# A change to a kernel

A Trainium2 kernel in raw Bass. Each change is traced through the code before it is run; then its result is given, and at the end why.

## The inputs

From the reference program:

~~~python
kernel_name = 'mk_gnn_resnorm_d2_gnn_r8_44e15b'
~~~

The reference program's inputs, by name, type and shape:

~~~text
x: float32 [6250, 128]
src: int32 [100000]
dst: int32 [100000]
edge_type_8: int32 [100000]
L0_gnn_bases: float32 [3, 4, 128, 128]
L0_gnn_comp: float32 [3, 8, 4]
L0_gnn_root: float32 [3, 128, 128]
L0_gnn_bias: float32 [3, 128]
L0_gnn_bn_weight: float32 [2, 128]
L0_gnn_bn_bias: float32 [2, 128]
L1_gnn_W_in: float32 [128, 64]
L1_gnn_b_in: float32 [64]
L1_gnn_W_out: float32 [64, 128]
L1_gnn_b_out: float32 [128]
~~~

## The kernel

This version passes the check below. Parts that the changes do not touch are left out, as marked.

~~~python
from contextlib import ExitStack
import numpy as np
import concourse.bass as bass
from concourse import mybir
ALU = mybir.AluOpType
ACT = mybir.ActivationFunctionType
F32 = mybir.dt.float32
F16 = mybir.dt.float16
BF16 = mybir.dt.bfloat16
I32 = mybir.dt.int32
N, E, D, H = 6250, 100000, 128, 64
R, BASES, LAYERS, HOPS = 8, 4, 3, 3
EPS = 1e-5
BW = 512
NB = -(-N // BW)
NP = NB * BW
NBLK = -(-N // 128)
NROW = NBLK * 128
LAST = N - (NBLK - 1) * 128
EP, EC = 125, 800
assert EP * EC == E
B = 16
Q = B // 2
NG = E // 256 + NB
NT = 2 * NG
NIT = -(-NT // B)
LAST_B = NT - B * (NIT - 1)
CH = 4
NCH = B // CH
LAST_CH = -(-LAST_B // CH)
NCHUNK = NCH * (NIT - 1) + LAST_CH
NTP = CH * NCHUNK
WB = 4
HI = BW // 128
TH = R * HI
DC = 6
DCOLS = DC * NIT * LAYERS
SB = 8
PB = 4
GROUP = 2 * 128
NODST = 1048576.0
NPAIR = R // 2
CROW = 2 * NBLK
CU = 16
CU2 = CU // 2
BY_ACT = 5
SU = 16
SH = SU // 2
EMPTY = 2048
RUNB = -(-NT // 128)
NSI = EC // SU
CUTS = (36, 43, NSI)
PAIR = 2048
# ... lines 54 to 56 left out
def fills(words):
    parts, at = [], 0
    while at < words:
        p = 128 if words - at >= 256 else (words - at) // 2
        per = min(EMPTY, (words - at) // p // 2 * 2)
        parts.append((at, p, per))
        at += p * per
    return parts
def build(nc, x, src, dst, etype, bases, comp, root, bias, bn_w, bn_b, w_in, b_in, w_out, b_out, out):
    with ExitStack() as ctx:
        def sb(name, shape, dt=F32):
            return ctx.enter_context(nc.sbuf_tensor(name, shape, dt))
        def sem(name):
            return ctx.enter_context(nc.semaphore(name))
        def dram(name, shape, dt=F32):
            return nc.dram_tensor(name, shape, dt).ap()
# ... lines 73 to 77 left out
        inv_sqrt_dram = dram("inv_sqrt", (NROW,))
        xT = sb("xT", [128, NP])
        agg = sb("agg", [128, NP])
        cur = sb("cur", [128, NP])
        bufD = sb("bufD", [128, NP])
        bufE = sb("bufE", [128, NP])
        sel = sb("sel", [128, SB, BW])
        msg = sb("msg", [128, B, D])
        slots = sb("slots", [128, NTP, 2])
# ... lines 87 to 95 left out
        bases_sb = sb("bases_sb", [128, BASES, D])
        comp_sb = sb("comp_sb", [128, LAYERS * R * BASES])
        root_sb = sb("root_sb", [128, LAYERS, D])
        bias_sb = sb("bias_sb", [128, LAYERS])
        bn_sb = sb("bn_sb", [128, 2, LAYERS - 1])
        w_in_sb = sb("w_in_sb", [128, 2 * H])
        w_out_sb = sb("w_out_sb", [2 * H, D])
        b_in_sb = sb("b_in_sb", [2 * H, 1])
        b_out_sb = sb("b_out_sb", [128, 1])
        iota = sb("iota", [128, BW])
        iota_types = sb("iota_types", [128, 3 * TH])
        iota16 = sb("iota16", [128, R * NBLK], F16)
        iota_group = sb("iota_group", [128, NTP // 2])
        ident = sb("ident", [128, 128])
        ident16 = sb("ident16", [128, 128], BF16)
        ones = sb("ones", [128, 128])
        mean_w = sb("mean_w", [128, 128])
        earlier = sb("earlier", [128, 128])
        zeros16 = sb("zeros16", [128, BW], F16)
        eps = sb("eps", [128, 1])
        stage_idx = sb("stage_idx", [128, B], I32)
        stage_addr = sb("stage_addr", [EP, SU], I32)
        stage_pay = sb("stage_pay", [EP, SU, 2])
        hist = sb("hist", [EP, NB + 1])
        small = sb("small", [128, 8, 16])
        small_i = sb("small_i", [128, 2, 16], I32)
        group_f = sb("group_f", [128, NTP // 2])
        stats = sb("stats", [128, NB, 6])
        moments = sb("moments", [128, 2])
        affine = sb("affine", [128, 4])
        def part(buf, at, cols, rows=EP, dt=F32):
            v = buf[0:rows, at:at + cols]
            return v if dt is F32 else v.bitcast(dt)
        src_i = part(bufD, 0, EC, dt=I32)
        dst_i = part(bufD, EC, EC, dt=I32)
        type_i = part(bufD, 2 * EC, EC, dt=I32)
        bucket_i = part(bufD, 3 * EC, EC, dt=I32)
        block_i = part(bufD, 4 * EC, EC, dt=I32)
        type_block = part(bufD, 5 * EC, EC)
        dst_low = part(bufD, 6 * EC, EC)
        bucket_f = part(bufD, 7 * EC, EC)
        inv_f = part(bufD, 0, R * NBLK, rows=128)
        rest_f = part(bufD, 512, 512, rows=CROW)
        inv_parts = part(bufD, 1024, 768, rows=CROW, dt=BF16).rearrange("p (a n) -> p a n", a=3)
        src_block = part(bufD, 4 * EC, DCOLS)
        src_low = part(bufD, 4 * EC + DCOLS, DCOLS)
        AT = 4 * EC + 2 * DCOLS
        DHOT = NBLK + 1 + 128
        degree_hot = part(bufD, AT, DC * DHOT // 2, dt=F16).rearrange("p (u n) -> p u n", u=DC)
        AT += DC * DHOT // 2
        deg_f = part(bufD, AT, 128, rows=NBLK)
        deg_r = part(bufD, AT + 128, 128, rows=NBLK)
        deg_out = part(bufD, AT + 256, 128, rows=NBLK)
        late_runs = bufD[:, 0:RUNB * 256].rearrange("p (j e w) -> p j e w", j=RUNB, w=2)
        in_bucket = part(bufE, 0, EC)
        running = part(bufE, EC, EC)
        position = part(bufE, 2 * EC, EC)
        term = part(bufE, 3 * EC, EC)
        HOT = R * NBLK + 128
        hot = part(bufE, 0, CU * HOT // 2, dt=F16).rearrange("p (u n) -> p u n", u=CU)
        away = part(bufE, CU * HOT // 2, CU * 64, dt=F16).rearrange("p (u n) -> p u n", u=CU)
        inv_count = bufE[0:3 * TH, 0:NB * 64].bitcast(BF16)
        inv_count_from = bufE[0:3 * TH, 0:PAIR // 2 + 64].bitcast(BF16)
        AT = NB * 64
# ... lines 160 to 170 left out
        rows = cur[:, 0:NROW].rearrange("p (b d) -> p b d", d=D)
        staging = sel[:, :, :].rearrange("p s n -> p (s n)")
        table_stage = staging.rearrange("p (s n) -> p s n", s=4)
        hop_stage = staging.rearrange("p (s n) -> p s n", s=8)
        empty = staging[:, 0:EMPTY].rearrange("p (t w) -> p t w", w=2)
        runs = msg[:, :, :].rearrange("p b d -> p (b d)")[:, 0:RUNB * 256].rearrange("p (j e w) -> p j e w", j=RUNB, w=2)
        psum = ctx.enter_context(nc.psum_tensor("psum", [128, 8, 512], F32))
# ... lines 178 to 180 left out
        empty_set, empty_out = sem("empty_set"), sem("empty_out")
        x_turned, x_kept = sem("x_turned"), sem("x_kept")
        hist_ready, base_ready = sem("hist_ready"), sem("base_ready")
        places_ready = sem("places_ready")
        placing = {k: sem(f"placing_{k}") for k in ("dst", "src")}
        rows_ready, rows_out = sem("rows_ready"), sem("rows_out")
        plan_ready, moved = sem("plan_ready"), sem("moved")
        dst_rank, rank_step = sem("dst_rank"), sem("rank_step")
        dst_placed, runs_in, runs_turned = sem("dst_placed"), sem("runs_in"), sem("runs_turned")
        degree_ready, degrees = sem("degree_ready"), sem("degrees")
        hot_ready, counted = sem("hot_ready"), sem("counted")
        keys_ready, away_ready, low_ready = sem("keys_ready"), sem("away_ready"), sem("low_ready")
        inv_found, inv_turned = sem("inv_found"), sem("inv_turned")
        inv_ready, inv_out, deg_ready, root_ready = sem("inv_ready"), sem("inv_out"), sem("deg_ready"), sem("root_ready")
        deg_done, deg_out_s, inv_clear, inv_in = sem("deg_done"), sem("deg_out_s"), sem("inv_clear"), sem("inv_in")
        scale_clear, scale_in = sem("scale_clear"), sem("scale_in")
        written = {k: [sem(f"written_{k}{h}") for h in range(2)] for k in ("dst", "src")}
        slots_ready = sem("slots_ready")
        weights_ready = sem("weights_ready")
        table_mm, table_act, table_dve = sem("table_mm"), sem("table_act"), sem("table_dve")
        table_out = [sem(f"table_out{s}") for s in range(4)]
        tables_used = sem("tables_used")
        root_mm, root_kept = sem("root_mm"), sem("root_kept")
        staged = sem("staged")
        gathered = [sem(f"gathered{b}") for b in range(B)]
        sel_ready, summed, added = sem("sel_ready"), sem("summed"), sem("added")
        hot_types, types_turned, types_kept, weight_rows, norms = sem("hot_types"), sem("types_turned"), sem("types_kept"), sem("weight_rows"), sem("norms")
        var_ready, std_ready, affine_ready, act_layer = sem("var_ready"), sem("std_ready"), sem("affine_ready"), sem("act_layer")
        ln_in, ln_mean, ln_centred, ln_square = sem("ln_in"), sem("ln_mean"), sem("ln_centred"), sem("ln_square")
        ln_var, ln_std, ln_out = sem("ln_var"), sem("ln_std"), sem("ln_out")
        squares_used, first_kept = sem("squares_used"), sem("first_kept")
        proj_mm, proj_kept, hop_scaled = sem("proj_mm"), sem("proj_kept"), sem("hop_scaled")
        hop_turned, hop_kept = sem("hop_turned"), sem("hop_kept")
        hop_out = [sem(f"hop_out{s}") for s in range(8)]
        agg_clear = sem("agg_clear")
        out_mm, out_biased = sem("out_mm"), sem("out_biased")
        out_turned, out_kept = sem("out_turned"), sem("out_kept")
        stored = sem("stored")
        passed = sem("passed")
        chunk = [slice(c * BW, (c + 1) * BW) for c in range(NB)]
        live = [slice(c * BW, min((c + 1) * BW, N)) for c in range(NB)]
        NXT = -(-NBLK // 4)
        HB = 7
        assert NBLK % HB == 0
        NHB = NBLK // HB
        CONVS = LAYERS + HOPS
        CONSTANTS = 14
        EMPTIES = ((edge_rows[E:2 * E, :], 2 * E), (placed["src"], 256 * NT), (placed["dst"], 2 * (128 * NT + E)))
        EMPTY_OUT = 16 * sum(len(fills(words)) for _, words in EMPTIES)
        PARAMS = 8 + LAYERS + 2 * (LAYERS - 1)
        blocks_of = [range(4 * m, min(4 * m + 4, NBLK)) for m in range(NXT)]
        def tiles(k, i, b=0):
            return NT * k + B * i + b
        def groups_of(k, i, q=0):
            return NG * k + Q * i + q
        def chunks(k, i, c=0):
            return NCHUNK * k + NCH * i + c
        def gathers(k, i, b):
            return 16 * ((NIT if b < LAST_B else NIT - 1) * k + i + 1)
        def turn_loop(engine, turn):
            with engine.Fori(0, NIT - 1) as i:
                turn(i, B)
            turn(NIT - 1, LAST_B)
        def apart(engine):
            engine.sem_inc(passed, 1)
        block = ctx.enter_context(nc.Block())
        @block.sync
        def _(sp):
            sp.dma_start(bases_sb[:, :, :], bases[0].rearrange("b i o -> i b o")).then_inc(bases_in, 16)
            sp.dma_start(comp_sb[:, :], comp.rearrange("(a l) r b -> a (l r b)", a=1).to_broadcast([128, LAYERS * R * BASES])).then_inc(bases_in, 16)
            sp.dma_start(dst_i, dst.rearrange("(p c) -> p c", p=EP)).then_inc(edges_in, 16)
            sp.dma_start(type_i, etype.rearrange("(p c) -> p c", p=EP)).then_inc(edges_in, 16)
# ... lines 253 to 263 left out
            for layer in range(LAYERS):
                sp.dma_start(bias_sb[:, layer:layer + 1], bias[layer].rearrange("(o a) -> o a", a=1)).then_inc(params_in, 16)
            for layer in range(LAYERS - 1):
                sp.dma_start(bn_sb[:, 0, layer:layer + 1], bn_w[layer].rearrange("(o a) -> o a", a=1)).then_inc(params_in, 16)
                sp.dma_start(bn_sb[:, 1, layer:layer + 1], bn_b[layer].rearrange("(o a) -> o a", a=1)).then_inc(params_in, 16)
            for half in range(2):
                here = slice(half * H, (half + 1) * H)
                sp.dma_start(w_in_sb[:, here], w_in).then_inc(params_in, 16)
                sp.dma_start(w_out_sb[here, :], w_out).then_inc(params_in, 16)
                sp.dma_start(b_in_sb[here, :], b_in.rearrange("(p a) -> p a", a=1)).then_inc(params_in, 16)
            sp.dma_start(b_out_sb[:, :], b_out.rearrange("(p a) -> p a", a=1)).then_inc(params_in, 16)
            def table(layer):
                for nb in range(NBLK):
                    n = NBLK * layer + nb
                    sp.wait_ge(table_act, n + 1)
                    if layer:
                        sp.wait_ge(table_dve, NBLK * (layer - 1) + nb + 1)
                    sp.dma_start(msg_table[nb * 128 * R:(nb + 1) * 128 * R, :].rearrange("(p r) d -> p (r d)", r=R),
                                 table_stage[:, n % 4, :]).then_inc(table_out[n % 4], 16)
            def load_runs(k, runs):
                for j in range(RUNB):
                    p = min(128, NT - j * 128)
                    sp.dma_start(runs[0:p, j, :, :].rearrange("p e w -> p (e w)"),
                                 placed[k][j * 128 * 128:(j * 128 + p) * 128, :].rearrange("(p e) w -> p (e w)", p=p)).then_inc(runs_in, 16)
# ... lines 288 to 308 left out
            for h in range(HI):
                sp.dma_start(inv_count[h:3 * TH:HI, 0:full * 128].rearrange("p (b n) -> p b n", n=128),
                             by_type[:, 0:full * BW].rearrange("a (b n) -> a b n", n=BW)[:, :, h * 128:(h + 1) * 128]).then_inc(inv_in, 16)
            sp.dma_start(inv_count[0:3 * TH:HI, full * 128:(full + 1) * 128], by_type[:, full * BW:NROW]).then_inc(inv_in, 16)
            for layer in range(1, LAYERS):
                sp.wait_ge(weights_ready, layer)
# ... lines 315 to 323 left out
            def load_scale():
                sp.dma_start(bufE[0:H, 0:NROW], inv_sqrt_dram.rearrange("(a n) -> a n", a=1).to_broadcast([H, NROW])).then_inc(scale_in, 16)
            load_scale()
            for hop in range(HOPS):
# ... lines 328 to 346 left out
        def _(pool):
            g = nc.gpsimd
            g.memset(empty[:, :, 0], 0.0).then_inc(empty_set, 1)
            g.memset(empty[:, :, 1], NODST).then_inc(empty_set, 1)
            g.memset(ones[:, :], 1.0).then_inc(constants, 1)
            g.memset(ident[:, :], 0.0).then_inc(constants, 1)
            g.memset(ident16[:, :], 0.0).then_inc(constants, 1)
            g.memset(zeros16[:, :], 0.0).then_inc(constants, 1)
            g.memset(eps[:, :], EPS).then_inc(constants, 1)
            g.memset(mean_w[:, :], 1.0 / D).then_inc(constants, 1)
            g.iota(iota[:, :], [[1, BW]], base=0, channel_multiplier=0, allow_small_or_imprecise_dtypes=True).then_inc(constants, 1)
            g.iota(iota16[:, :], [[1, R * NBLK]], base=0, channel_multiplier=0, allow_small_or_imprecise_dtypes=True).then_inc(constants, 1)
            g.iota(iota_group[:, :], [[1, NTP // 2]], base=0, channel_multiplier=0, allow_small_or_imprecise_dtypes=True).then_inc(constants, 1)
            g.iota(iota_types[:, :], [[0, 3], [1, TH]], base=0, channel_multiplier=0, allow_small_or_imprecise_dtypes=True).then_inc(constants, 1)
            pool.wait_ge(constants, 10)
            for m in (ident, ident16):
# ... lines 363 to 367 left out
            def place(k, first, last):
                def turn(i, peeled=False):
                    for h in range(2):
                        if not peeled:
                            pool.wait_ge(written[k][h], 16 * SH * i)
                        here = slice(h * SH, (h + 1) * SH)
                        g.tensor_copy(stage_addr[:, here], address[k][:, bass.ds(SU * i + h * SH, SH)]).then_inc(placing[k], 1)
                        g.tensor_copy(stage_pay[:, here, :], payload[k][:, bass.ds(SU * i + h * SH, SH), :]).then_inc(placing[k], 1)
                        pool.wait_ge(placing[k], 4 * i + 2 * h + 2)
                        apart(pool)
                        for c in range(h * SH, (h + 1) * SH):
                            g.indirect_dma_start(out=placed[k][0:128 * NT, :], out_offset=bass.IndirectOffsetOnAxis(ap=stage_addr[:, c:c + 1], axis=0),
                                                 in_=stage_pay[:, c, :], in_offset=None).then_inc(written[k][h], 16)
# ... lines 381 to 385 left out
            def gather(k):
                table, width = (msg_table, D) if k < LAYERS else (hop_table, H)
                def turn(i, n):
                    for b in range(n):
                        if b % CH == 0:
                            pool.wait_ge(staged, chunks(k, i, b // CH) + 1)
                        pool.wait_ge(summed, tiles(k, i, b) + 1)
                        apart(pool)
                        g.indirect_dma_start(out=msg[:, b, 0:width], out_offset=None, in_=table,
                                             in_offset=bass.IndirectOffsetOnAxis(ap=stage_idx[:, b:b + 1], axis=0)).then_inc(gathered[b], 16)
                turn_loop(pool, turn)
            def squares(n):
                for c in range(NB):
                    at = NB * n + c
                    pool.wait_ge(ln_centred, at + 1)
                    if c >= 4:
                        pool.wait_ge(ln_var, at - 3)
                    g.tensor_tensor(sel[:, c % 4, :], agg[:, chunk[c]], agg[:, chunk[c]], ALU.mult).then_inc(ln_square, 1)
            pool.wait_ge(empty_out, EMPTY_OUT)
            pool.wait_ge(places_ready, 1)
# ... lines 406 to 428 left out
        def _(act):
            a = nc.scalar
            def stage(i, c):
                a.copy(stage_idx[:, c * CH:(c + 1) * CH], slots[:, bass.ds(B * i + c * CH, CH), 0]).then_inc(staged, 1)
# ... lines 433 to 440 left out
                def ahead(i, n):
                    for c in range(n):
                        for b in range(c * CH, (c + 1) * CH):
                            act.wait_ge(gathered[b], gathers(k, i, b))
                        stage(i + 1, c)
# ... lines 446 to 448 left out
            def count_low():
                o = R * NBLK
                act.wait_ge(keys_ready, 1)
                def half(i, h, peeled=False):
                    for u in range(CU2 * h, CU2 * h + BY_ACT):
                        last = a.activation(away[:, u, :], iota16[0:EP, 0:128], ACT.Abs, bias=dst_low[:, bass.ds(CU * i + u, 1)], scale=-1.0)
                    last.then_inc(away_ready, 1)
                    act.wait_ge(away_ready, 2 * i + h + 1)
                    if not peeled:
                        act.wait_ge(counted, CU * i + CU2 * h + BY_ACT - CU)
                    a.activation(hot[:, CU2 * h:CU2 * h + BY_ACT, o:o + 128], away[:, CU2 * h:CU2 * h + BY_ACT, :],
                                 ACT.Relu, bias=ones[0:EP, 0:1], scale=-1.0).then_inc(low_ready, 1)
                for h in range(2):
                    half(0, h, peeled=True)
                with act.Fori(1, EC // CU) as i:
                    for h in range(2):
                        half(i, h)
            def keep_types():
                act.sem_inc(types_kept, WB)
                def keep(i, c):
                    act.wait_ge(types_turned, WB + WB * i + c + 1)
                    act.wait_ge(weight_rows, WB * i + c + 1)
                    a.copy(type_rows[:, c, :], psum[0:3 * TH, 4 + c, :]).then_inc(types_kept, 1)
                with act.Fori(0, NCHUNK // WB) as i:
                    for c in range(WB):
                        keep(i, c)
                for c in range(NCHUNK % WB):
                    keep(NCHUNK // WB, c)
            def table(layer):
                for nb in range(NBLK):
                    n = NBLK * layer + nb
                    act.wait_ge(table_mm, n + 1)
                    if n >= 4:
                        act.wait_ge(table_out[n % 4], 16 * (n // 4))
                    if layer == 0:
                        a.copy(table_stage[:, n % 4, 512:1024], psum[:, 2 * (n % 3) + 1, :])
                    a.copy(table_stage[:, n % 4, 0:512], psum[:, 2 * (n % 3), :]).then_inc(table_act, 1)
            def root_part(layer):
                for c in range(NB):
                    act.wait_ge(root_mm, NB * layer + c + 1)
                    a.activation(agg[:, chunk[c]], psum[:, c % 6, :], ACT.Identity, bias=bias_sb[:, layer:layer + 1]).then_inc(root_kept, 1)
            act.wait_ge(params_in, 16 * PARAMS)
            act.wait_ge(constants, CONSTANTS)
            for m in range(NXT):
                act.wait_ge(x_turned, m + 1)
                w = len(blocks_of[m]) * 128 if m < NXT - 1 else LAST
                a.copy(xT[:, m * BW:m * BW + w], psum[:, m % 4, 0:w]).then_inc(x_kept, 1)
            act.wait_ge(empty_out, EMPTY_OUT)
            table(0)
            root_part(0)
            act.wait_ge(rows_ready, 1)
            act.dma_start(edge_rows[0:E, :].rearrange("(p c) w -> p (c w)", p=EP), payload["dst"][:, :, :].rearrange("p c w -> p (c w)")).then_inc(rows_out, 16)
            count_low()
            keep_types()
            for layer in range(LAYERS):
                conv(layer)
                if layer == LAYERS - 1:
                    act.wait_ge(deg_ready, 1)
                    a.activation(deg_r, deg_r, ACT.Sqrt).then_inc(root_ready, 1)
                    break
                act.wait_ge(var_ready, layer + 1)
                a.activation(affine[:, 0:1], moments[:, 1:2], ACT.Sqrt, bias=eps[:, 0:1]).then_inc(std_ready, 1)
                act.wait_ge(affine_ready, layer + 1)
                for c in range(NB):
                    a.activation(cur[:, live[c]], agg[:, live[c]], ACT.Relu, bias=affine[:, 3:4], scale=affine[:, 2:3]).then_inc(act_layer, 1)
                table(layer + 1)
                root_part(layer + 1)
            def deviations(n):
                for c in range(NB):
                    at = NB * n + c
                    act.wait_ge(ln_var, at + 1)
                    if c >= 4:
                        act.wait_ge(ln_out, at - 3)
                    a.activation(sel[:, 4 + c % 4, :], psum[:, 4 + c % 4, :], ACT.Sqrt, bias=eps[:, 0:1]).then_inc(ln_std, 1)
            deviations(0)
            act.wait_ge(deg_out_s, 16)
            for c in range(NB):
                act.wait_ge(proj_mm, c + 1)
                a.activation(cur[0:H, chunk[c]], psum[0:H, c % 4, :], ACT.Identity, bias=b_in_sb[0:H, 0:1]).then_inc(proj_kept, 1)
                a.activation(bufD[H:2 * H, chunk[c]], psum[H:2 * H, c % 4, :], ACT.Identity, bias=b_in_sb[H:2 * H, 0:1]).then_inc(first_kept, 1)
            for hop in range(HOPS):
                for m in range(NHB):
                    act.wait_ge(hop_turned, NHB * hop + m + 1)
                    if hop:
                        act.wait_ge(hop_out[m], 16 * hop)
                    a.copy(hop_stage[:, m, 0:HB * H], psum[:, m, 0:HB * H]).then_inc(hop_kept, 1)
                conv(LAYERS + hop)
            for c in range(NB):
                act.wait_ge(out_mm, c + 1)
                a.activation(cur[:, chunk[c]], psum[:, c % 8, :], ACT.Identity, bias=b_out_sb[:, 0:1], scale=1.0 / (HOPS + 1)).then_inc(out_biased, 1)
            deviations(1)
            for m in range(NXT):
                act.wait_ge(out_turned, m + 1)
                w = len(blocks_of[m]) * D
                a.copy(cur[:, m * BW:m * BW + w], psum[:, m % 4, 0:w]).then_inc(out_kept, 1)
        @block.tensor
        def _(pe):
            t = nc.tensor
            pe.sem_inc(summed, B)
            pe.sem_inc(added, PB)
            pe.sem_inc(types_turned, WB)
            pe.sem_inc(weight_rows, WB)
            pe.sem_inc(degrees, DC)
            pe.wait_ge(constants, CONSTANTS)
            pe.wait_ge(rows_in, 32)
            for m in range(NXT):
                if m >= 4:
                    pe.wait_ge(x_kept, m - 3)
                for j, nb in enumerate(blocks_of[m]):
                    p = 128 if nb < NBLK - 1 else LAST
                    last = t.transpose(psum[:, m % 4, j * 128:j * 128 + p], rows[0:p, nb, :], ident[0:p, 0:p])
                last.then_inc(x_turned, 1)
            def edges_before(n):
                pe.wait_ge(hist_ready, n + 1)
                t.matmul(psum[0:EP, 6, 0:NB], earlier[0:EP, 0:EP], hist[:, 0:NB], start=True, stop=True)
                t.matmul(psum[:, 7, 0:NB + 1], ones[0:EP, :], hist[:, :], start=True, stop=True).then_inc(base_ready, 1)
            def count_types():
                def product(low, high, **flags):
                    return t.matmul(psum[:, 4, 0:R * NBLK], low, high, skip_group_check=True, **flags)
                product(zeros16[0:EP, 0:128], zeros16[0:EP, 0:R * NBLK], start=True, stop=False)
                with pe.Fori(0, EC // CU) as i:
                    for u in range(CU):
# ... lines 571 to 573 left out
                        product(hot[:, u, R * NBLK:R * NBLK + 128], hot[:, u, 0:R * NBLK], start=False, stop=False).then_inc(counted, 1)
                product(zeros16[0:EP, 0:128], zeros16[0:EP, 0:R * NBLK], start=False, stop=True).then_inc(counted, 1)
                pe.wait_ge(inv_found, 1)
                for j in range(NPAIR):
                    last = t.transpose(psum[0:CROW, 5, j * 128:(j + 1) * 128], inv_f[:, j * CROW:(j + 1) * CROW], ident[:, :])
                last.then_inc(inv_turned, 1)
            def edge_weights():
                pe.wait_ge(inv_in, 16 * (HI + 1))
                def turn_types(i, c):
                    pe.wait_ge(hot_types, WB * i + c + 1)
                    pe.wait_ge(types_kept, WB * i + c + 1)
                    for j in range(CH):
                        last = t.matmul(psum[0:3 * TH, 4 + c, j * 128:(j + 1) * 128], type_hot[:, c * CH + j, :],
                                        ident16[:, :], start=True, stop=True)
                    last.then_inc(types_turned, 1)
                def spread_weights(i, c):
                    pair = pe.value_load(bucket_pairs[0:1, bass.ds(WB * i + c, 1)], min_val=0, max_val=PAIR * PAIR - 1)
                    columns = (pair & (PAIR - 1), pair >> (PAIR.bit_length() - 1))
                    pe.wait_ge(types_kept, WB + WB * i + c + 1)
                    pe.wait_ge(norms, WB * i + c + 1)
                    apart(pe)
                    for j in range(CH):
                        last = t.matmul(psum[:, c, j * 128:(j + 1) * 128], type_rows[:, c, j * 128:(j + 1) * 128],
                                        inv_count_from[:, bass.ds(columns[j // 2], 128)], start=True, stop=True)
                    last.then_inc(weight_rows, 1)
                for c in range(WB):
# ... lines 600 to 611 left out
            def turn_runs(n, runs):
                pe.wait_ge(runs_in, 16 * RUNB * (n + 1))
                for w in range(2):
                    for j in range(RUNB):
                        p = min(128, NT - j * 128)
                        last = t.transpose(psum[:, 2 * w + j // 4, j % 4 * 128:j % 4 * 128 + p], runs[0:p, j, :, w], ident[0:p, 0:p])
                last.then_inc(runs_turned, 1)
            def table_blocks(layer, source, first, last_block):
                for nb in range(first, last_block):
                    n = NBLK * layer + nb
                    if nb >= 3:
                        pe.wait_ge(table_act, n - 2)
                        if layer:
                            pe.wait_ge(table_dve, n - 2 - NBLK)
                    if layer:
                        pe.wait_ge(act_layer, NB * (layer - 1) + nb // 4 + 1)
                    for half in range(2):
                        last = t.matmul(psum[:, 2 * (n % 3) + half, :], source[:, nb * 128:(nb + 1) * 128],
                                        weights[:, half * 4:half * 4 + 4, :].rearrange("p r d -> p (r d)"), start=True, stop=True)
                    last.then_inc(table_mm, 1)
            def root_product(layer, source):
                pe.wait_ge(table_act, NBLK * (layer + 1))
                if layer:
                    pe.wait_ge(table_dve, NBLK * layer)
                for c in range(NB):
                    if c >= 6:
                        pe.wait_ge(root_kept, NB * layer + c - 5)
                    t.matmul(psum[:, c % 6, :], root_sb[:, layer, :], source[:, chunk[c]], start=True, stop=True).then_inc(root_mm, 1)
            def degree(block, low, **flags):
                return t.matmul(psum[0:NBLK, 7, 0:128], block, low, skip_group_check=True, **flags)
            def conv(k):
                width = D if k < LAYERS else H
                if k < LAYERS:
                    pe.wait_ge(root_kept, NB * (k + 1))
                def turn(i, n):
                    for b in range(n):
                        pe.wait_ge(sel_ready, tiles(k, i, b) + 1)
                        pe.wait_ge(gathered[b], gathers(k, i, b))
                        if b % 2 == 0:
                            pe.wait_ge(added, groups_of(k, i, b // 2) + 1)
                        t.matmul(psum[0:width, b // 2 % PB, :], msg[:, b, 0:width], sel[:, b % SB, :],
                                 start=b % 2 == 0, stop=b % 2 == 1).then_inc(summed, 1)
                        if k < LAYERS and b < DC:
                            pe.wait_ge(degree_ready, DC * (NIT * k + i) + b + 1)
                            u = degree_hot[:, b, :]
                            degree(u[:, 0:NBLK], u[:, NBLK + 1:NBLK + 129], start=False, stop=False).then_inc(degrees, 1)
                turn_loop(pe, turn)
            def moments_of(n):
                for c in range(NB):
                    at = NB * n + c
                    pe.wait_ge(ln_in, at + 1)
                    if c >= 4:
                        pe.wait_ge(ln_centred, at - 3)
                    t.matmul(psum[:, c % 4, :], mean_w[:, :], agg[:, chunk[c]], start=True, stop=True).then_inc(ln_mean, 1)
                for c in range(NB):
                    at = NB * n + c
                    pe.wait_ge(ln_square, at + 1)
                    if c >= 4:
                        pe.wait_ge(ln_std, at - 3)
                    t.matmul(psum[:, 4 + c % 4, :], mean_w[:, :], sel[:, c % 4, :], start=True, stop=True).then_inc(ln_var, 1)
            pe.wait_ge(x_kept, NXT)
            pe.wait_ge(weights_ready, 1)
            table_blocks(0, xT, 0, NBLK // 3)
            edges_before(0)
            table_blocks(0, xT, NBLK // 3, NBLK)
            edges_before(1)
            root_product(0, xT)
            pe.wait_ge(root_kept, NB)
            count_types()
            turn_runs(0, runs)
            pe.wait_ge(slots_ready, 1)
            edge_weights()
            pe.wait_ge(norms, WB + NCHUNK)
            degree(zeros16[0:EP, 0:NBLK], zeros16[0:EP, 0:128], start=True, stop=False)
            for layer in range(LAYERS):
                conv(layer)
                if layer < LAYERS - 1:
                    pe.wait_ge(weights_ready, layer + 2)
                    table_blocks(layer + 1, cur, 0, NBLK)
                    root_product(layer + 1, cur)
            degree(zeros16[0:EP, 0:NBLK], zeros16[0:EP, 0:128], start=False, stop=True).then_inc(degrees, 1)
            pe.wait_ge(added, PB + groups_of(LAYERS, 0))
            turn_runs(1, late_runs)
            pe.wait_ge(slots_ready, 2)
            moments_of(0)
            for c in range(NB):
                pe.wait_ge(ln_out, c + 1)
                if c >= 4:
                    pe.wait_ge(first_kept, c - 3)
                t.matmul(psum[:, c % 4, :], w_in_sb[:, :], xT[:, chunk[c]], start=True, stop=True).then_inc(proj_mm, 1)
            for hop in range(HOPS):
                for m in range(NHB):
# ... lines 704 to 706 left out
                    for j in range(HB):
                        nb = m * HB + j
                        last = t.transpose(psum[:, m, j * H:(j + 1) * H], cur[0:H, nb * 128:(nb + 1) * 128], ident[0:H, 0:H])
                    last.then_inc(hop_turned, 1)
                pe.wait_ge(hop_kept, NHB * (hop + 1))
                conv(LAYERS + hop)
            for c in range(NB):
                pe.wait_ge(hop_scaled, NB * HOPS + c + 1)
                if c >= 8:
                    pe.wait_ge(out_biased, c - 7)
                t.matmul(psum[:, c % 8, :], w_out_sb[:, :], bufD[:, chunk[c]], start=True, stop=True).then_inc(out_mm, 1)
            pe.wait_ge(out_biased, NB)
            moments_of(1)
            for m in range(NXT):
                pe.wait_ge(ln_out, NB + m + 1)
                if m >= 4:
                    pe.wait_ge(out_kept, m - 3)
                for j, nb in enumerate(blocks_of[m]):
                    last = t.transpose(psum[:, m % 4, j * 128:(j + 1) * 128], xT[:, nb * 128:(nb + 1) * 128], ident[:, :])
                last.then_inc(out_turned, 1)
        @block.vector
        def _(dve):
            v = nc.vector
            steps = [0]
            def link(ins):
                steps[0] += 1
                ins.then_inc(dve_step, 1)
                dve.wait_ge(dve_step, steps[0])
            def make_weights(layer):
# ... lines 736 to 738 left out
                for b in range(BASES):
                    for r in range(R):
                        at = (layer * R + r) * BASES + b
                        factor = comp_sb[:, at:at + 1]
                        if b == 0:
                            last = v.tensor_scalar(weights[:, r, :], bases_sb[:, b, :], factor, None, ALU.mult)
                        else:
                            last = v.scalar_tensor_tensor(out=weights[:, r, :], in0=bases_sb[:, b, :], scalar=factor,
                                                          in1=weights[:, r, :], op0=ALU.mult, op1=ALU.add)
                        if b == BASES - 1 and r == R - 1:
                            last.then_inc(weights_ready, 1)
                        elif r == R - 1 or b == BASES - 1:
                            link(last)
            dve.sem_inc(norms, WB)
            link(v.memset(xT[:, N:NP], 0.0))
            make_weights(0)
            dve.wait_ge(edges_in, 64)
            link(v.memset(hist[:, :], 0.0))
            dve.wait_ge(constants, CONSTANTS)
            whole, shifted = (small_i[:, j, 0:NB] for j in range(2))
            totals, groups, upto, first, base = (small[:, j, 0:NB] for j in range(5))
            def plan_groups(k, n):
                dve.wait_ge(base_ready, n + 1)
# ... lines 762 to 809 left out
            link(v.tensor_copy(payload["dst"][:, :, 1], dst_i))
            v.scalar_tensor_tensor(out=payload["dst"][:, :, 0], in0=src_i, scalar=float(R), in1=type_i, op0=ALU.mult, op1=ALU.add).then_inc(rows_ready, 1)
            link(v.tensor_scalar(bucket_i, dst_i, shift, None, ALU.logical_shift_right))
            link(v.tensor_copy(bucket_f, bucket_i))
# ... lines 814 to 827 left out
                def rank_link(ins):
                    ranked[0] += 1
                    ins.then_inc(rank_step, 1)
                    dve.wait_ge(rank_step, ranked[0])
# ... lines 832 to 838 left out
            def hot_turn(i, peeled=False):
                for u in range(CU):
                    if not peeled:
                        dve.wait_ge(counted, CU * i + u + 1 - CU)
                    last = v.tensor_scalar(hot[:, u, 0:o], iota16[0:EP, 0:o], type_block[:, bass.ds(CU * i + u, 1)], None, ALU.is_equal)
                    if u % CU2 >= BY_ACT:
                        last = v.tensor_scalar(hot[:, u, o:o + 128], iota16[0:EP, 0:128], dst_low[:, bass.ds(CU * i + u, 1)], None, ALU.is_equal)
                    last.then_inc(hot_ready, 1)
# ... lines 847 to 855 left out
            link(v.tensor_scalar(inv_f, psum[:, 4, 0:R * NBLK], 1.0, None, ALU.max))
            v.reciprocal(inv_f, inv_f).then_inc(inv_found, 1)
            v.memset(inv_count, 0.0).then_inc(inv_clear, 1)
            dve.wait_ge(inv_turned, 1)
# ... lines 860 to 866 left out
            def keep_slots(k, n):
                dve.wait_ge(runs_turned, n + 1)
                if n == 0:
                    link(v.memset(slots[:, NT:NTP, 0], 0.0))
                    link(v.memset(slots[:, NT:NTP, 1], NODST))
                for h, (lo, hi) in enumerate(((0, BW), (BW, NT))):
                    link(v.tensor_copy(slots[:, lo:hi, 0], psum[:, h, 0:hi - lo]))
                    last = v.scalar_tensor_tensor(out=slots[:, lo:hi, 1].rearrange("p (g t) -> p g t", t=2),
                                                  in0=bucket[k][:, lo // 2:hi // 2].unsqueeze(2).to_broadcast([128, (hi - lo) // 2, 2]),
                                                  scalar=-float(HI), in1=psum[:, 2 + h, 0:hi - lo].rearrange("p (g t) -> p g t", t=2),
                                                  op0=ALU.mult, op1=ALU.add)
                    if h == 0:
                        link(last)
                last.then_inc(slots_ready, 1)
                dve.wait_ge(slots_ready, n + 1)
            def table(layer):
                for nb in range(NBLK):
                    n = NBLK * layer + nb
                    dve.wait_ge(table_mm, n + 1)
                    if n >= 4:
                        dve.wait_ge(table_out[n % 4], 16 * (n // 4))
                    v.tensor_copy(table_stage[:, n % 4, 512:1024], psum[:, 2 * (n % 3) + 1, :]).then_inc(table_dve, 1)
            def conv(k):
# ... lines 890 to 898 left out
                def select(i, b):
                    dve.wait_ge(summed, B + tiles(k, i, b) + 1 - SB)
                    column = bass.ds(B * i + b, 1)
                    weight = (norm[:, column], ALU.is_equal, ALU.mult) if k < LAYERS else (None, ALU.is_equal)
                    v.tensor_scalar(sel[:, b % SB, :], iota[:, :], slots[:, column, 1], *weight).then_inc(sel_ready, 1)
                    if k < LAYERS and b < DC:
                        at = DC * (NIT * k + i) + b
                        dve.wait_ge(degrees, at + 1)
                        u = degree_hot[:, b, :]
                        v.tensor_scalar(u[:, 0:NBLK], iota16[0:EP, 0:NBLK], src_block[:, bass.ds(at, 1)], None, ALU.is_equal)
                        v.tensor_scalar(u[:, NBLK + 1:NBLK + 129], iota16[0:EP, 0:128], src_low[:, bass.ds(at, 1)], None,
                                        ALU.is_equal).then_inc(degree_ready, 1)
                def add(i, q, column):
                    dve.wait_ge(summed, B + tiles(k, i) + 2 * q + 2)
                    dve.wait_ge(added, PB + groups_of(k, i, q))
                    at = agg[0:width, bass.ds(column * HI, BW)]
                    v.tensor_tensor(at, at, psum[0:width, q % PB, :], ALU.add).then_inc(added, 1)
                def turn(i, n):
                    columns = []
                    for q in range(n // 2):
                        columns.append(dve.value_load(bucket[which][0:1, bass.ds(Q * i + q, 1)], min_val=0, max_val=(NB - 1) * 128))
                        select(i, 2 * q)
                        select(i, 2 * q + 1)
                        if q >= 2:
                            add(i, q - 2, columns[q - 2])
                    add(i, n // 2 - 2, columns[-2])
                    add(i, n // 2 - 1, columns[-1])
                turn_loop(dve, turn)
                dve.wait_ge(added, PB + groups_of(k + 1, 0))
            def edge_weights():
                def hot_types_of(i, c):
                    dve.wait_ge(types_turned, WB * i + c + 1)
                    v.tensor_tensor(type_hot[:, c * CH:(c + 1) * CH, :],
                                    type_f[:, bass.ds((WB * i + c) * CH, CH)].unsqueeze(2).to_broadcast([128, CH, 3 * TH]),
                                    iota_types[:, :].unsqueeze(1).to_broadcast([128, CH, 3 * TH]), ALU.is_equal).then_inc(hot_types, 1)
                def take(i, c):
                    dve.wait_ge(weight_rows, WB + WB * i + c + 1)
                    dve.wait_ge(norms, WB * i + c + 1)
                    for j in range(CH):
                        at = bass.ds((WB * i + c) * CH + j, 1)
                        last = v.scalar_tensor_tensor(out=unread[:, c * CH + j, :], in0=iota[:, 0:128], scalar=low_f[:, at],
                                                      in1=psum[:, c, j * 128:(j + 1) * 128], op0=ALU.is_equal, op1=ALU.mult,
                                                      accum_out=norm[:, at])
                    last.then_inc(norms, 1)
                for c in range(WB):
                    hot_types_of(0, c)
                turns, rest = divmod(NCHUNK, WB)
                with dve.Fori(1, turns) as i:
                    for c in range(WB):
                        hot_types_of(i, c)
                        take(i - 1, c)
                for c in range(WB):
                    if c < rest:
                        hot_types_of(turns, c)
                    take(turns - 1, c)
                for c in range(rest):
                    take(turns, c)
                dve.wait_ge(norms, WB + NCHUNK)
            def normalise(n, other):
                base = NB * n
                for c in range(NB):
                    if n:
                        dve.wait_ge(out_biased, c + 1)
                    v.tensor_tensor(agg[:, chunk[c]], xT[:, chunk[c]], other[:, chunk[c]], ALU.add).then_inc(ln_in, 1)
                for c in range(NB):
                    dve.wait_ge(ln_mean, base + c + 1)
                    v.tensor_tensor(agg[:, chunk[c]], agg[:, chunk[c]], psum[:, c % 4, :], ALU.subtract).then_inc(ln_centred, 1)
                for c in range(NB):
                    dve.wait_ge(ln_std, base + c + 1)
                    link(v.reciprocal(sel[:, 4 + c % 4, :], sel[:, 4 + c % 4, :]))
                    v.tensor_tensor(xT[:, chunk[c]], agg[:, chunk[c]], sel[:, 4 + c % 4, :], ALU.mult).then_inc(ln_out, 1)
            keep_slots("dst", 0)
            link(v.tensor_copy(type_t, slots[:, :, 0]))
            link(v.tensor_scalar(type_t, type_t, R - 1, None, ALU.bitwise_and))
            link(v.tensor_copy(key_t, slots[:, :, 1]))
            link(v.tensor_scalar(high_t, key_t, 7, None, ALU.logical_shift_right))
            link(v.tensor_scalar(key_t, key_t, 127, None, ALU.bitwise_and))
            link(v.scalar_tensor_tensor(out=type_f, in0=type_t, scalar=float(HI), in1=high_t, op0=ALU.mult, op1=ALU.add))
            link(v.tensor_copy(low_f, key_t))
            edge_weights()
            for layer in range(LAYERS):
                if layer + 1 < LAYERS:
                    make_weights(layer + 1)
                conv(layer)
                if layer == 0:
                    v.memset(bufE[0:H, NROW:NP], 0.0).then_inc(scale_clear, 1)
                if layer == LAYERS - 1:
                    break
                for c in range(NB):
                    last = v.bn_stats(stats[:, c, :], agg[:, live[c]])
                link(last)
                v.bn_aggr(moments[:, :], stats[:, :, :].rearrange("p c s -> p (c s)")).then_inc(var_ready, 1)
                dve.wait_ge(std_ready, layer + 1)
                link(v.reciprocal(affine[:, 1:2], affine[:, 0:1]))
                link(v.tensor_tensor(affine[:, 2:3], affine[:, 1:2], bn_sb[:, 0, layer:layer + 1], ALU.mult))
                link(v.tensor_tensor(affine[:, 0:1], moments[:, 0:1], affine[:, 2:3], ALU.mult))
                v.tensor_tensor(affine[:, 3:4], bn_sb[:, 1, layer:layer + 1], affine[:, 0:1], ALU.subtract).then_inc(affine_ready, 1)
                table(layer + 1)
            dve.wait_ge(degrees, DC + DCOLS + 1)
            link(v.tensor_copy(deg_f, psum[0:NBLK, 7, 0:128]))
            v.tensor_scalar(deg_r, deg_f, 1.0, None, ALU.max).then_inc(deg_ready, 1)
            dve.wait_ge(root_ready, 1)
            link(v.reciprocal(deg_r, deg_r))
            v.scalar_tensor_tensor(out=deg_out, in0=deg_f, scalar=0.0, in1=deg_r, op0=ALU.is_gt, op1=ALU.mult).then_inc(deg_done, 1)
            keep_slots("src", 1)
            normalise(0, agg)
            dve.wait_ge(scale_in, 16)
            scale, sums, scaled, edge_sums = bufE[0:H, :], bufD[0:H, :], cur[0:H, :], agg[0:H, :]
            for c in range(NB):
                dve.wait_ge(proj_kept, c + 1)
                v.tensor_tensor(scaled[:, chunk[c]], scaled[:, chunk[c]], scale[:, chunk[c]], ALU.mult).then_inc(hop_scaled, 1)
            dve.wait_ge(hop_scaled, NB)
            link(v.tensor_tensor(scale, scale, scale, ALU.mult))
            for hop in range(HOPS):
                link(v.memset(edge_sums, 0.0))
# ... lines 1014 to 1016 left out
                for c in range(NB):
                    v.tensor_tensor(scaled[:, chunk[c]], edge_sums[:, chunk[c]], scale[:, chunk[c]], ALU.mult).then_inc(hop_scaled, 1)
                if hop == 0:
                    link(v.tensor_copy(sums, edge_sums))
# ... lines 1021 to 1026 left out
            for c in range(NB):
                link(v.tensor_tensor(sums[:, chunk[c]], sums[:, chunk[c]], edge_sums[:, chunk[c]], ALU.add))
                v.tensor_tensor(sums[:, chunk[c]], sums[:, chunk[c]], scale[:, chunk[c]], ALU.mult).then_inc(hop_scaled, 1)
            normalise(1, cur)
_INS = ["x", "src", "dst", "edge_type_8", "L0_gnn_bases", "L0_gnn_comp", "L0_gnn_root", "L0_gnn_bias", "L0_gnn_bn_weight",
        "L0_gnn_bn_bias", "L1_gnn_W_in", "L1_gnn_b_in", "L1_gnn_W_out", "L1_gnn_b_out"]
def kernel(**inputs):
    import concourse.bacc as bacc
    from concourse.bass_utils import run_bass_kernel_spmd
    nc = bacc.Bacc("TRN2", target_bir_lowering=False, num_devices=1)
    arrays, args = {}, []
    for name in _INS:
        a = np.ascontiguousarray(inputs[name])
        arrays[f"in_{name}"] = a
        args.append(nc.dram_tensor(f"in_{name}", a.shape, mybir.dt.from_np(a.dtype), kind="ExternalInput").ap())
    args.append(nc.dram_tensor("out", (N, D), F32, kind="ExternalOutput").ap())
    build(nc, *args)
    return run_bass_kernel_spmd(nc, [arrays], core_ids=[0]).results[0]["out"]
~~~

## The check

Each version is built for the chip and then run in the instruction-level simulator with its race detector on. The run must end, and the outputs must be finite and agree with the reference within bounds. A version can fail by a data race, a semaphore race, a deadlock, NaN or inf, wrong values, a read of memory that it has not written, or a refusal by the build. The simulator fills memory that was never written with NaN and refuses most reads of bytes that still belong to an earlier tile.

## Change 1, to the kernel above

~~~diff
--- before.py
+++ after.py
@@ -123,6 +123,7 @@
         stats = sb("stats", [128, NB, 6])
         moments = sb("moments", [128, 2])
         affine = sb("affine", [128, 4])
+        deviation = sb("deviation", [128, NB * HI])
         def part(buf, at, cols, rows=EP, dt=F32):
             v = buf[0:rows, at:at + cols]
             return v if dt is F32 else v.bitcast(dt)
@@ -208,6 +209,7 @@
         var_ready, std_ready, affine_ready, act_layer = sem("var_ready"), sem("std_ready"), sem("affine_ready"), sem("act_layer")
         ln_in, ln_mean, ln_centred, ln_square = sem("ln_in"), sem("ln_mean"), sem("ln_centred"), sem("ln_square")
         ln_var, ln_std, ln_out = sem("ln_var"), sem("ln_std"), sem("ln_out")
+        ln_diagonal, ln_spread = sem("ln_diagonal"), sem("ln_spread")
         squares_used, first_kept = sem("squares_used"), sem("first_kept")
         proj_mm, proj_kept, hop_scaled = sem("proj_mm"), sem("proj_kept"), sem("hop_scaled")
         hop_turned, hop_kept = sem("hop_turned"), sem("hop_kept")
@@ -517,9 +519,8 @@
                 for c in range(NB):
                     at = NB * n + c
                     act.wait_ge(ln_var, at + 1)
-                    if c >= 4:
-                        act.wait_ge(ln_out, at - 3)
-                    a.activation(sel[:, 4 + c % 4, :], psum[:, 4 + c % 4, :], ACT.Sqrt, bias=eps[:, 0:1]).then_inc(ln_std, 1)
+                    here = slice(c * HI, (c + 1) * HI)
+                    a.activation(deviation[:, here], psum[:, 4 + c % 2, here], ACT.Sqrt, bias=eps[:, 0:1]).then_inc(ln_std, 1)
             deviations(0)
             act.wait_ge(deg_out_s, 16)
             for c in range(NB):
@@ -663,12 +664,25 @@
                     if c >= 4:
                         pe.wait_ge(ln_centred, at - 3)
                     t.matmul(psum[:, c % 4, :], mean_w[:, :], agg[:, chunk[c]], start=True, stop=True).then_inc(ln_mean, 1)
-                for c in range(NB):
+                def variances(c):
                     at = NB * n + c
                     pe.wait_ge(ln_square, at + 1)
-                    if c >= 4:
-                        pe.wait_ge(ln_std, at - 3)
-                    t.matmul(psum[:, 4 + c % 4, :], mean_w[:, :], sel[:, c % 4, :], start=True, stop=True).then_inc(ln_var, 1)
+                    if c >= 2:
+                        pe.wait_ge(ln_std, at - 1)
+                    for j in range(HI):
+                        last = t.matmul(psum[:, 4 + c % 2, c * HI + j:c * HI + j + 1], sel[:, c % 4, j * 128:(j + 1) * 128], mean_w[:, 0:1], start=True, stop=True)
+                    last.then_inc(ln_var, 1)
+                def spread(c):
+                    at = NB * n + c
+                    pe.wait_ge(ln_diagonal, at + 1)
+                    if c >= 2:
+                        pe.wait_ge(ln_out, at - 1)
+                    t.matmul(psum[:, 6 + c % 2, :], ones[:, :], sel[:, 4 + c % 4, :], start=True, stop=True).then_inc(ln_spread, 1)
+                for c in range(NB + 2):
+                    if c < NB:
+                        variances(c)
+                    if c >= 2:
+                        spread(c - 2)
             pe.wait_ge(x_kept, NXT)
             pe.wait_ge(weights_ready, 1)
             table_blocks(0, xT, 0, NBLK // 3)
@@ -963,10 +977,18 @@
                 for c in range(NB):
                     dve.wait_ge(ln_mean, base + c + 1)
                     v.tensor_tensor(agg[:, chunk[c]], agg[:, chunk[c]], psum[:, c % 4, :], ALU.subtract).then_inc(ln_centred, 1)
-                for c in range(NB):
-                    dve.wait_ge(ln_std, base + c + 1)
-                    link(v.reciprocal(sel[:, 4 + c % 4, :], sel[:, 4 + c % 4, :]))
-                    v.tensor_tensor(xT[:, chunk[c]], agg[:, chunk[c]], sel[:, 4 + c % 4, :], ALU.mult).then_inc(ln_out, 1)
+                for c in range(NB + 2):
+                    if c < NB:
+                        dve.wait_ge(ln_std, base + c + 1)
+                        here = deviation[:, c * HI:(c + 1) * HI]
+                        link(v.reciprocal(here, here))
+                        if c >= 4:
+                            dve.wait_ge(ln_spread, base + c - 3)
+                        v.tensor_tensor(sel[:, 4 + c % 4, :].rearrange("p (b n) -> p b n", n=128), ident[:, :].unsqueeze(1).to_broadcast([128, HI, 128]),
+                                        here.unsqueeze(2).to_broadcast([128, HI, 128]), ALU.mult).then_inc(ln_diagonal, 1)
+                    if c >= 2:
+                        dve.wait_ge(ln_spread, base + c - 1)
+                        v.tensor_tensor(xT[:, chunk[c - 2]], agg[:, chunk[c - 2]], psum[:, 6 + c % 2, :], ALU.mult).then_inc(ln_out, 1)
             keep_slots("dst", 0)
             link(v.tensor_copy(type_t, slots[:, :, 0]))
             link(v.tensor_scalar(type_t, type_t, R - 1, None, ALU.bitwise_and))
~~~

### Trace

1. The diff, hunk by hunk.
   - SBUF gains `deviation` [128, NB*HI] fp32.
   - Two semaphores are added, `ln_diagonal` and `ln_spread`.
   - ACT `deviations`: the target moves from `sel[:, 4 + c % 4, :]` to `deviation[:, here]`. The source becomes 4 columns of bank 4 + c % 2, and the `ln_out` wait goes.
   - PE `moments_of`: one 512-column variance product becomes four one-column products in banks 4/5. A `spread` product is added in banks 6/7, two chunks behind.
   - DVE `normalise`: reciprocal on 4 columns, a diagonal written to `sel[:, 4 + c % 4, :]`, and the final multiply reads PSUM bank 6 + c % 2, two chunks late.

2. Constants. N = 6250 gives NB = 13, NP = 6656, HI = 4, so `deviation` has 52 columns (208 bytes). NBLK = 49, LAST = 106, NG = 403, NT = 806. The growth is small and the full total cannot be formed, because some allocations are left out.

3. Is the new arithmetic right? The stationary operand is `sel[:, c % 4, j*128:(j+1)*128]` (feature by node) and the moving one is `mean_w[:, 0:1]` (1/128). lhsT.T @ rhs gives out[p, 0] = the sum over features of square/128 for node 512c + 128j + p, in column 4c + j. ACT reads columns 4c..4c+3, the same ones, and takes sqrt(var + eps). After the reciprocal, the diagonal holds ident[k, n] * dev[k, b]. The product with `ones` gives dev[n, b] on every output partition at column 128b + n. `agg[:, chunk[c - 2]]` has node 512(c-2) + 128b + n there, so the values agree.

4. Accumulation flags. Each column product has start=True and stop=True. The Trainium skill's PSUM page says the start clears bits over the bank × quadrants, not data. Column 4c + 1 therefore does not harm column 4c, and nothing accumulates. The highest column is 51, within one bank, and the 512-column spread fills exactly one 2 KiB bank.

5. Banks 4/5, PE against ACT. At c = 2 PE writes bank 4 after `ln_std` >= at - 1 = 1, so ACT has finished chunk 0. At c = 3 the wait is 2. At c = 12 it is 11: chunks 0..10 are read, and chunk 10 was the last in bank 4. For n = 1, c = 0 there is no wait, but the out products wait on `out_biased` NB before `moments_of(1)`, and the chain through `ln_out` covers the old ACT reads.

6. Banks 6/7, PE against DVE. spread(2) waits `ln_out` >= 1, so chunk 0 has left bank 6. spread(12) waits for 11, covering chunk 10. DVE at c = 2 waits `ln_spread` >= 1 and reads bank 6 + 0; chunk 0 is there. At c = 14 it waits for 13 and reads bank 6; chunk 12 is there. ACT touches only banks 4/5 in this phase and the mean reads use 0..3, so no pair meets in a bank.

7. Could the first spread hit the degree accumulator in bank 7? DVE copies `psum[0:NBLK, 7, 0:128]` into `deg_f` with a `link` before `normalise(0)`. spread(1) waits for `ln_diagonal` 2, raised later on DVE. Ordered.

8. Who next writes bank 6? The hop transposes use banks 0..6. The projection loop has waited for `ln_out` 13 by then, so DVE's last reads are done. ACT's reads of banks 4/5 precede those through `ln_std`.

9. Diagonal slots 4..7. DVE rewrites slot 4 at c = 4 after `ln_spread` >= 1 (chunk 0 read), and slot 4 at c = 12 after 9 (chunk 8 read). Before c = 0 the slots were read by conv matmuls; each `add` waits on `summed` through the last tile, so DVE has observed them. For n = 1, three hop convolutions stand between, and the same `add` waits precede `normalise(1)`.

10. Slots 0..3, GpSimd against PE. `squares` at c = 4 waits `ln_var` >= 1. The increment sits on the fourth product of chunk 0. The Trainium skill's TensorE page says matmuls complete in program order, so all four reads are finished.

11. Does the removed ACT wait on `ln_out` leave anything open? It guarded ACT's writes of `sel` slots, and ACT no longer writes them. `deviation` columns are distinct per c within one n. For n = 1, ACT's write follows `ln_var` 14, whose PE chain follows `ln_diagonal` 13 of n = 0, hence every DVE read of n = 0. Closed by spread(12) waiting `ln_diagonal` 13.

12. Same-engine dependence on DVE: the reciprocal writes `here`, and the diagonal multiply reads it. `link` waits on `dve_step` between them. The in-place reciprocal itself follows `ln_std` base + c + 1.

13. Deadlock? PE order: var0, var1, var2, spread0, var3, spread1, ..., var12, spread10, spread11, spread12. DVE: diag0, diag1, diag2, out0, diag3, out1, ... var2 needs std0, which needs only var0. spread0 needs diag0; out0 needs spread0; diag4 needs spread0, issued at PE trip 2. A middle trip, c = 7: var7 needs std5, spread5 needs diag5 and out3, and out3 is DVE trip 5 needing spread3 from PE trip 5. The last: spread12 needs diag12 and out10; out10 needs spread10 at PE trip 12. GpSimd needs var(c-4), always earlier. No cycle. For n = 1 all counts shift by 13, matching `base` and `at`.

14. The spread mixes nodes of a 128-block: would a NaN in one padding node poison real ones, since 0 * NaN is NaN? Block 48 holds nodes 6144..6271, of which 6250..6271 are padding. `xT[:, N:NP]` is set to 0. `root_product` reads full chunks of `cur` and `root_part` writes full chunks of `agg`; in the second normalisation `cur` comes from bufD, whose rows H:2H hold the projection of `xT` and whose rows 0:H are scaled by `scale`, whose tail is cleared and whose `deg_out` is 0 for unused nodes. The already-used full-chunk reads of `cur` rest on a first writer partly in left-out lines. From the printed writers the padding is finite, and variance 0 gives 1/sqrt(1e-5), about 316, finite.

15. Operands. The diagonal multiply has two SBUF inputs, both from partition 0. The final multiply has one PSUM input. The one-column products are fp32 into PSUM. `ident`, `ones` and `mean_w` are built by GpSimd and covered by `constants`, which PE and DVE await. The new semaphores have single producers, PE and DVE respectively.

16. Weighing: no fault found. The riskiest new access is the diagonal rewrite of slots 4..7, closed by `dve.wait_ge(ln_spread, base + c - 3)`; next is padding entering a shared block sum, closed by finite padding. Residual doubt is the unseen space total. The forecast is that the version passes.

Verdict before the run: it passes the check (chance of passing: 88 in 100).

### Result

The version passed the check.

## Why change 1 passed

A near version failed with a data race:

~~~text
PsumBankConflict: PSUM bank conflict (core 0): Activation READ(psum) and the earlier PE WRITE(psum) both use PSUM bank 4, partitions 0-31, and nothing orders them: the earlier instruction is PE instruction #6199 and engine Activation is only synchronized with PE instructions through #6191.
Prior Instruction I-6048 :  PE Matmult out=[dt.float32@psum_set+2059:[[4096, 128], [1, 1]]] in=[dt.float32@mean_w_set:[[128, 128], [1, 1]], dt.float32@sel_set+1408:[[4096, 128], [1, 128]]] start_tensor_calc=True stop_tensor_calc=True tile_size=(128, 128) tile_position=(0, 0)  update:S[ln_var]++1
[cut]
~~~

From that version to this one:

~~~diff
--- before.py
+++ after.py
@@ -521,5 +521,5 @@
                     act.wait_ge(ln_var, at + 1)
                     here = slice(c * HI, (c + 1) * HI)
-                    a.activation(deviation[:, here], psum[:, 4, here], ACT.Sqrt, bias=eps[:, 0:1]).then_inc(ln_std, 1)
+                    a.activation(deviation[:, here], psum[:, 4 + c % 2, here], ACT.Sqrt, bias=eps[:, 0:1]).then_inc(ln_std, 1)
             deviations(0)
             act.wait_ge(deg_out_s, 16)
@@ -668,13 +668,15 @@
                     at = NB * n + c
                     pe.wait_ge(ln_square, at + 1)
+                    if c >= 2:
+                        pe.wait_ge(ln_std, at - 1)
                     for j in range(HI):
-                        last = t.matmul(psum[:, 4, c * HI + j:c * HI + j + 1], sel[:, c % 4, j * 128:(j + 1) * 128], mean_w[:, 0:1], start=True, stop=True)
+                        last = t.matmul(psum[:, 4 + c % 2, c * HI + j:c * HI + j + 1], sel[:, c % 4, j * 128:(j + 1) * 128], mean_w[:, 0:1], start=True, stop=True)
                     last.then_inc(ln_var, 1)
                 def spread(c):
                     at = NB * n + c
                     pe.wait_ge(ln_diagonal, at + 1)
-                    if c >= 3:
-                        pe.wait_ge(ln_out, at - 2)
-                    t.matmul(psum[:, 5 + c % 3, :], ones[:, :], sel[:, 4 + c % 4, :], start=True, stop=True).then_inc(ln_spread, 1)
+                    if c >= 2:
+                        pe.wait_ge(ln_out, at - 1)
+                    t.matmul(psum[:, 6 + c % 2, :], ones[:, :], sel[:, 4 + c % 4, :], start=True, stop=True).then_inc(ln_spread, 1)
                 for c in range(NB + 2):
                     if c < NB:
@@ -987,5 +989,5 @@
                     if c >= 2:
                         dve.wait_ge(ln_spread, base + c - 1)
-                        v.tensor_tensor(xT[:, chunk[c - 2]], agg[:, chunk[c - 2]], psum[:, 5 + (c - 2) % 3, :], ALU.mult).then_inc(ln_out, 1)
+                        v.tensor_tensor(xT[:, chunk[c - 2]], agg[:, chunk[c - 2]], psum[:, 6 + c % 2, :], ALU.mult).then_inc(ln_out, 1)
             keep_slots("dst", 0)
             link(v.tensor_copy(type_t, slots[:, :, 0]))
~~~

The easiest place to break is PSUM bank 4. In the near version PE writes each chunk's variance there in four one-column products while ACT may still be reading an earlier chunk's columns.

The near version kept every chunk in bank 4, with no `ln_std` wait on PE. Its message names a PE write at `psum_set+2059`. Since 4 × 512 + 11 = 2059, this is bank 4, column 11, so c = 2, j = 3; `sel_set+1408` = 2 × 512 + 3 × 128 agrees. ACT was synchronized only through PE #6191, eight instructions before #6199. The ACT read is likely that of chunk 0, which the message does not name. Different columns do not help: by the message and the Trainium skill's page on PSUM, the conflict goes by bank and 32-partition quadrant.

This version alternates with `psum[:, 4 + c % 2, ...]` on both engines and adds `if c >= 2: pe.wait_ge(ln_std, at - 1)`. At c = 2, PE waits for 1, so ACT has read chunk 0. At c = 12 it waits for 11, which covers chunk 10, the last user of bank 4. While ACT reads chunk c, PE can write only chunk c + 1, in the other bank.

For n = 1, `pe.wait_ge(out_biased, NB)` guards the first two chunks. Spread products moved to banks 6 and 7, held by `pe.wait_ge(ln_out, at - 1)`.

The trace in hindsight. The forecast was right. Step 5 decided it: the alternating bank with the `ln_std` wait is exactly what the near version lacked. Steps 6, 9 and 13 recount correctly.

One clause of step 5 is false: "the out products wait on `out_biased` NB". Those products wait on `c - 7`, at most 5. The wait for NB = 13 stands on PE after them, just before `moments_of(1)`, and it gives the protection claimed. Step 15 swaps the producers, if "respectively" follows the order of step 1: DVE raises `ln_diagonal` and PE raises `ln_spread`. Each still has a single producer, so the conclusion stands.

Step 14 rested partly on left-out lines: finite padding in the last chunk was inferred. The passing run settles that no padding NaN reached the outputs through the diagonal product in the simulator. The pass also settles the space total left open in steps 2 and 16. Timing on a chip was not run.

To carry over. When a chunked PSUM result is packed into separate columns of one bank, check for each chunk that the writer waits for the other engine's last read of that bank, because disjoint columns in the same quadrants still conflict.
